# A change to a kernel

A Trainium2 kernel in raw Bass. Each change is traced through the code before it is run; then its result is given, and at the end why.

## The inputs

From the reference program:

~~~python
kernel_name = 'mk_macaron_d1_jaxref_r8_591c04'
~~~

The reference program's inputs, by name, type and shape:

~~~text
L0_attn_x: float32 [4, 512, 128]
L0_attn_Wa: float32 [128, 16]
L0_attn_ba: float32 [16]
L0_attn_We: float32 [128, 16]
L0_attn_be: float32 [16]
L0_attn_Wi: float32 [128, 128]
L0_attn_Wo: float32 [128, 128]
L0_attn_Wv: float32 [128, 128]
L0_attn_Wout: float32 [128, 128]
L0_attn_chi: float32 [16]
L0_attn_beta_p: float32 [16]
L0_attn_iv_p: float32 [16]
L0_attn_ov_p: float32 [16]
L0_ffn_gate_w: float32 [128, 8]
L0_ffn_Wg: float32 [8, 128, 256]
L0_ffn_Wu: float32 [8, 128, 256]
L0_ffn_Wd: float32 [8, 256, 128]
~~~

## The kernel

This version passes the check below. Parts that the changes do not touch are left out, as marked.

~~~python
import math
from contextlib import ExitStack
import concourse.bass as bass
from concourse import mybir
P = 128
F32 = mybir.dt.float32
F32R = mybir.dt.float32r
F16 = mybir.dt.float16
BF16 = mybir.dt.bfloat16
U32 = mybir.dt.uint32
I32 = mybir.dt.int32
ALU = mybir.AluOpType
ACT = mybir.ActivationFunctionType
AX = mybir.AxisListType
LOWEST = -3.0e38
LN_EPS = 1e-5
SUM_EPS = 1e-8
class Steps:
    def __init__(self, eng, sem, turn=0, per=0):
        self.eng, self.sem, self.before, self.n, self.per = eng, sem, turn * per, 0, per
    def did(self, ins):
        self.n += 1
        ins.then_inc(self.sem, 1)
    def settle(self):
        self.eng.wait_ge(self.sem, self.before + self.n)
    def end_turn(self):
        assert self.n == self.per, (self.n, self.per)
def macaron_block(nc, x_in, Wa, ba, We, be, Wi, Wo, Wv, Wout, chi, beta_p, iv_p, ov_p, gate_w, Wg, Wu, Wd, out):
    B, S, D = x_in.shape
    H = Wa.shape[1]
    DH = D // H
    E, _, I = Wg.shape
    K = max(1, int(S / E * 2))
    C = S // P
    CL = C // 2
    T = B * C
    BE = B * E
    MI = I // P
    G = 4
    HG = H // G
    PARTS = 4
    ROWS = PARTS * DH
    TILE = P // 2
    MAX_ROW = TILE - 1
    PAIRS = HG // 2
    VW = 32
    SCORE_SCALE = 1.0 / math.sqrt(DH)
    assert D == P and K == P and S == 512 and DH == 8 and H == 16 and MI == 2 and E == 8 and BE == 32
    with ExitStack() as ctx:
        def sb(name, shape, dt=F32):
            return ctx.enter_context(nc.sbuf_tensor(name, shape, dt))
        def sem(name):
            return ctx.enter_context(nc.semaphore(name))
# ... lines 54 to 58 left out
        earlier = sb("earlier", [P, P], F16)
# ... lines 60 to 139 left out
        parts_dram = nc.dram_tensor("parts_dram", [2, B, H, DH, PARTS, S], F32, kind="Internal").ap()
        k_rows_dram = nc.dram_tensor("k_rows_dram", [TILE - ROWS, G * PAIRS * S], F32, kind="Internal").ap()
        ps = ctx.enter_context(nc.psum_tensor("ps", [P, 8, 512], F32))
# ... lines 143 to 152 left out
        def by(n, name):
            return [sem(f"{name}{i}") for i in range(n)]
        dve_norm, var_ready, std_ready = by(3, "dve_norm"), by(3, "var_ready"), by(3, "std_ready")
        xn_ready, xn_turned, xnT_ready = by(3, "xn_ready"), by(3, "xn_turned"), by(3, "xnT_ready")
# ... lines 157 to 173 left out
        scatter_ready = by(2, "scatter_ready")
        scatter_done = by(2, "scatter_done")
        scattered, moeT_ready = by(2, "scattered"), by(2, "moeT_ready")
        moe_turned, x_added = by(2, "moe_turned"), by(2, "x_added")
        qk_projected, qk_hi_ready, qk_lo_ready = sem("qk_projected"), sem("qk_hi_ready"), sem("qk_lo_ready")
        hi_stored, lo_stored = ([by(2, f"{name}_stored{u}_") for u in range(2)] for name in ("hi", "lo"))
        vae_projected, vae_ready = sem("vae_projected"), sem("vae_ready")
        gate_exp_ready, gate_one_ready, gates_ready = sem("gate_exp_ready"), sem("gate_one_ready"), sem("gates_ready")
        swap_ready, wout_swapped, dve_rot, act_rot, rot_ready = (
            sem("swap_ready"), sem("wout_swapped"), sem("dve_rot"), sem("act_rot"), sem("rot_ready"))
        stacks_loaded, max_rows_loaded = by(G, "stacks_loaded"), by(G, "max_rows_loaded")
        max_scores_ready = sem("max_scores_ready")
        max_taken = sem("max_taken")
        max_turned, max_rows_ready = sem("max_turned"), sem("max_rows_ready")
        scores_ready = sem("scores_ready")
        probs_ready = sem("probs_ready")
        probs_used = sem("probs_used")
        values_ready = sem("values_ready")
        heads_copied = sem("heads_copied")
        heads_turned = sem("heads_turned")
        dve_heads = sem("dve_heads")
        heads_normed = sem("heads_normed")
        combined_turned, combinedT_ready = sem("combined_turned"), sem("combinedT_ready")
        attention_out, x_attended = sem("attention_out"), sem("x_attended")
        RING = 3
        head_starts = [(hidden_ready[l], MI) for l in range(2)] + [(weighted_ready[l], 1) for l in range(2)] + [
            (scatter_done[l], 2) for l in range(2)] + [
            (max_taken, RING), (scores_ready, 1), (probs_ready, RING), (probs_used, C), (heads_copied, 1),
            (heads_turned, 2), (heads_normed, 1)]
        MAX_UNITS = HG * C
        EXP_UNITS = C * HG
        STACK_DMAS = 2 * 2 * 16
        def ring_bank(step, u):
            return (MAX_UNITS * step + u) % RING
        def max_unit(u):
            return u // HG, (u + 1) % HG
        def ring_wait(n, step, u, first_step):
            return n * MAX_UNITS + (u + 1 + (RING - 1 if step == first_step and u == 0 else 0))
        TURN_BANK, OUT_BANK = (0, 0, 0, 4), (1, 1, 1, 5)
        HEADS_AT, TURN_AT = 3, 4
        NORM_AT = 9
        def after(i, o, per, more=0):
            return i * (2 * per) + (per * o + more)
        def pick_bank(n):
            return 2 + 2 * (n % 3)
        block = ctx.enter_context(nc.Block())
        @block.sync
        def _(sp):
            for b in range(B):
                sp.dma_start(x[:, b * C:(b + 1) * C, :], x_in[b].rearrange("(c p) d -> p c d", p=P)).then_inc(x_loaded[b], 16)
            sp.dma_start(gate_sb[:], gate_w).then_inc(gate_loaded, 16)
            def load_expert(l, e, u):
                sp.dma_start(w_gu[:, u:u + 1, 0, :], Wg.rearrange("e d i -> d e i")[:, bass.ds(e, 1), :]).then_inc(expert_loaded[l][u], 16)
                sp.dma_start(w_gu[:, u:u + 1, 1, :], Wu.rearrange("e d i -> d e i")[:, bass.ds(e, 1), :]).then_inc(expert_loaded[l][u], 16)
                sp.dma_start(wd_sb[:, u:u + 1], Wd.rearrange("e (m p) d -> p e m d", p=P)[:, bass.ds(e, 1)]).then_inc(expert_loaded[l][u], 16)
            load_expert(0, 0, 0)
            load_expert(0, 1, 1)
            for dst, src in ((wi_sb[:], Wi), (wo_sb[:], Wo), (wvae_sb[:, 0:D], Wv), (wvae_sb[:, D:D + H], Wa),
                             (wvae_sb[:, D + H:], We), (wout_sb[:], Wout),
                             (bias_row[:, D:D + H], ba.rearrange("(a h) -> a h", a=1).broadcast_to([P, H])),
                             (bias_row[:, D + H:], be.rearrange("(a h) -> a h", a=1).broadcast_to([P, H]))):
                sp.dma_start(dst, src).then_inc(attn_weights_loaded, 16)
            for n, param in enumerate((beta_p, iv_p, ov_p, chi)):
                each_row = param.rearrange("(h r a) -> h r a", r=1, a=1).broadcast_to([H, DH, 1])
                sp.dma_start(head_params[:, n:n + 1], each_row).then_inc(attn_weights_loaded, 16)
            sp.wait_ge(consts_made, 7)
            quarter_rows = k_rows_dram.rearrange("r (q n t) -> (r q) n t", q=4, t=S // 2)
            sp.dma_start(quarter_rows, zeros[:].bitcast(F32).unsqueeze(1).broadcast_to([P, 4, S // 2])).then_inc(k_rows_stored, 16)
            sp.wait_ge(k_rows_stored, 16)
            sp.wait_ge(ones_row_made, 1)
            sp.dma_start(k_rows_dram[TILE - ROWS - 1:TILE - ROWS].rearrange("r (a t) -> r a t", t=64),
                         ones_row[:].unsqueeze(1).broadcast_to([1, G * PAIRS * S // 64, 64])).then_inc(k_rows_stored, 16)
            def load_experts(l):
                with sp.Fori(1, E // 2) as i:
                    for u in range(2):
                        sp.wait_ge(down_done[l], 2 * i + (u - 1))
                        load_expert(l, 2 * i + u, u)
            load_experts(0)
            def store_parts(b):
                for half, (parts, ready, stored) in enumerate(((part_hi, qk_hi_ready, hi_stored), (part_lo, qk_lo_ready, lo_stored))):
                    for qk in range(2):
                        blocks = parts_dram[qk, b].rearrange("h d (m n) t -> m n (h d) t", m=2)
                        sp.wait_ge(ready, 2 * b + qk + 1)
                        twice = blocks[half] if qk == 0 else blocks[:, half]
                        sp.dma_start(twice.rearrange("n r t -> r n t"),
                                     parts[:, b % 2, qk, :].bitcast(F32).unsqueeze(1).broadcast_to([P, 2, S])).then_inc(stored[b % 2][qk], 16)
            def load_stacks(b, g):
                for qk, stack in enumerate((q_stack, k_stack)):
                    rows = parts_dram[qk].rearrange("b (g pp jj) d a t -> g jj b (d a) pp t", g=G, pp=PAIRS)
                    for jj in range(2):
                        sp.dma_start(stack[TILE * jj:TILE * jj + ROWS, g].bitcast(F32),
                                     rows[g, jj, bass.ds(b, 1)].squeeze(0)).then_inc(stacks_loaded[g], 16)
            def load_max_rows(n, g):
                sp.wait_ge(max_rows_ready, n + 1)
                for jj in range(2):
                    row = q_stack[TILE * jj + MAX_ROW:TILE * jj + TILE, g]
                    sp.dma_start(row.bitcast(F32).rearrange("r pp (c t) -> r (pp c) t", c=C),
                                 max_rows[2 * C * jj:2 * C * (jj + 1), g % 2, :].bitcast(F32)).then_inc(max_rows_loaded[g], 16)
# ... lines 272 to 309 left out
        def _(pool):
# ... lines 311 to 332 left out
            def attention_constants():
                nc.gpsimd.memset(bias_row[:, 0:D], 0.0).then_inc(pool_consts, 1)
                nc.gpsimd.memset(v_ext[:], 0.0).then_inc(pool_consts, 1)
                pool.wait_ge(pool_consts, 4)
                nc.gpsimd.memset(v_ext[:, :, :, :, DH + 1:DH + 2], 1.0).then_inc(attention_consts, 1)
            def halves(l):
                for b in range(B):
                    t = slice(b * C, (b + 1) * C)
                    pool.wait_ge(xn_ready[2 * l], C * (b + 1))
                    nc.gpsimd.tensor_copy(xn_hi[:, t], xn[:, t]).then_inc(pool_halves[l], 1)
                    pool.wait_ge(pool_halves[l], b + 1)
                    nc.gpsimd.tensor_tensor(xn_lo[:, t], xn[:, t], xn_hi[:, t], ALU.subtract).then_inc(halves_ready[l], 1)
            def affinity_parts(l):
# ... lines 346 to 349 left out
                sources = (aff, rest[:, 0], rest[:, 1])
                done = 0
                for n in range(3):
                    for cl in range(CL):
                        last = nc.gpsimd.tensor_copy(parts[:, cl, :, :, 2 + n], sources[n][:, cl])
                        last.then_inc(pool_facts[l] if n < 2 else facts_ready[l], 1)
                    if n < 2:
                        done += CL
                        pool.wait_ge(pool_facts[l], done)
                        for cl in range(CL):
                            nc.gpsimd.tensor_tensor(rest[:, n, cl], sources[n][:, cl], parts[:, cl, :, :, 2 + n], ALU.subtract).then_inc(pool_facts[l], 1)
                        done += CL
                        pool.wait_ge(pool_facts[l], done)
            def split_weights(l):
                def split(i, o):
                    u = o % 2
                    pool.wait_ge(w_hi_ready[l], after(i, o, 1, 1))
                    nc.gpsimd.tensor_tensor(w_lo[:, u].rearrange("p k i -> p (k i)"), w_gu[:, u].rearrange("p k i -> p (k i)"),
                                            w_hi[:, u].rearrange("p k i -> p (k i)").bitcast(F32), ALU.subtract).then_inc(w_lo_ready[l], 1)
                split(0, 0)
                split(0, 1)
                with pool.Fori(0, E // 2 - 1) as i:
                    for o in (2, 3):
                        split(i, o)
# ... lines 374 to 379 left out
            def extend_values(b):
                for g in range(G):
                    if not isinstance(b, int):
                        pool.wait_ge(probs_used, b * (C * G) + (C * (g - G) + 2 * C))
                    heads = slice(g * HG, (g + 1) * HG)
                    ex = expression[:, bass.ds(b * C, C), heads].unsqueeze(3)
                    v = vae[:, bass.ds(b * C, C), g * HG * DH:(g + 1) * HG * DH].rearrange("p c (j d) -> p c j d", d=DH)
                    nc.gpsimd.tensor_tensor(v_ext[:, g, :, :, 0:DH], v, ex.broadcast_to([P, C, HG, DH]), ALU.mult).then_inc(values_ready, 1)
                    nc.gpsimd.tensor_copy(v_ext[:, g, :, :, DH:DH + 1], ex).then_inc(values_ready, 1)
# ... lines 389 to 395 left out
        def _(act):
            def root(n, b):
                t = slice(b * C, (b + 1) * C)
                act.wait_ge(var_ready[n], C * (b + 1))
                nc.scalar.activation(std[:, t], mean_var[:, t, 1], ACT.Sqrt, bias=norm_eps[:]).then_inc(std_ready[n], 1)
            def copy_xnT(n, b):
                act.wait_ge(xn_turned[n], b + 1)
                nc.scalar.copy(xnT[:, b, :], ps[:, b, :]).then_inc(xnT_ready[n], 1)
            def rotation():
                act.wait_ge(attn_weights_loaded, 16 * 12)
                nc.scalar.activation(hp[:, 0:3], head_params[:, 0:3], ACT.Exp, scale=-1.0).then_inc(act_rot, 1)
                nc.scalar.activation(hp[:, 3:4], head_params[:, 3:4], ACT.Tanh).then_inc(act_rot, 1)
                act.wait_ge(rot_ready, 1)
                nc.scalar.activation(hp[:, 10:12], hp[:, 8:10], ACT.Sin).then_inc(act_rot, 1)
            def round_weights(l, i, o):
                u = o % 2
                act.wait_ge(expert_loaded[l][u], 48 * i + 48 * (o // 2) + 48)
                if o > 1:
                    act.wait_ge(gate_up_done[l], after(i, o, 2 * MI, -2 * MI))
                nc.scalar.copy(w_hi[:, u].rearrange("p k i -> p (k i)"), w_gu[:, u].rearrange("p k i -> p (k i)")).then_inc(w_hi_ready[l], 1)
            def route(l):
# ... lines 417 to 422 left out
                for n in range(2 * B):
                    b, first = n // 2, 4 * (n % 2)
                    act.wait_ge(gathered[l], n + 1)
                    for k, picked in enumerate((picked_hi, picked_lo)):
                        nc.scalar.copy(picked[:, first:first + 4, b, :],
                                       ps[:, pick_bank(n) + k, :].rearrange("p (e s) -> p e s", e=4)).then_inc(picked_ready[l], 1)
            def experts(l):
                def silus(i, o):
                    for m in range(MI):
                        act.wait_ge(gate_up_done[l], after(i, o, 2 * MI, 2 * m + 1))
                        act.wait_ge(hidden_ready[l], after(i, o, MI, m + 1))
                        nc.scalar.activation(silu[:, m, :], ps[:, 4 + 2 * m, :], ACT.Silu).then_inc(silu_ready[l], 1)
                def copy_down(i, o):
                    act.wait_ge(down_done[l], after(i, o, 1, 1))
                    nc.scalar.copy(down_out[:], ps[:, 6, :]).then_inc(down_copied[l], 1)
# ... lines 438 to 457 left out
            def copy_qk_hi(b):
                for qk in range(2):
                    act.wait_ge(qk_projected, 2 * b + qk + 1)
                    if b >= 2:
                        act.wait_ge(hi_stored[b % 2][qk], 16 * (b // 2))
                    nc.scalar.copy(part_hi[:, b % 2, qk, :], ps[:, 4 + qk, :]).then_inc(qk_hi_ready, 1)
            def copy_max_rows(n, slot):
                act.wait_ge(max_turned, n + 1)
                nc.scalar.copy(max_rows[:, slot, :], ps[0:HG * C, 7, 0:P]).then_inc(max_rows_ready, 1)
            root(1, 0)
            copy_xnT(1, 0)
            root(1, 1)
            copy_qk_hi(0)
            root(1, 2)
            copy_xnT(1, 1)
            copy_xnT(1, 2)
            root(1, 3)
            copy_qk_hi(1)
            copy_xnT(1, 3)
            copy_qk_hi(2)
            copy_qk_hi(3)
            copy_max_rows(0, 0)
            act.wait_ge(vae_ready, T // 2)
            nc.scalar.activation(gate_exp, vae[:, :, D:], ACT.Exp, scale=-1.0).then_inc(gate_exp_ready, 1)
            def copy_heads(n, slot):
                act.wait_ge(probs_used, n * C + 2 * C)
                act.wait_ge(heads_turned, n + 1)
                nc.scalar.copy(heads_out[:, slot, :], ps[:, 6, :]).then_inc(heads_copied, 1)
            def attend(b, step, has_before, has_next):
                n, g = b * G + step, step % G
                for u in range(EXP_UNITS):
                    act.wait_ge(scores_ready, n * EXP_UNITS + (u + 2))
                    if u % HG == 0:
                        act.wait_ge(probs_used, n * C + (u // HG + 1))
                    nc.scalar.activation(probs[:, u // HG, u % HG, :], ps[:, RING + ring_bank(step, u), :],
                                         ACT.Exp, scale=SCORE_SCALE).then_inc(probs_ready, 1)
                    if u == 2 and has_next:
                        copy_max_rows(n + 1, (g + 1) % 2)
                    if u == HEADS_AT and has_before:
                        copy_heads(n - 1, (g - 1) % 2)
            attend(0, 0, False, True)
            with act.Fori(0, B - 1) as b:
                for step in range(1, G + 1):
                    attend(b, step, True, True)
            for step in range(1, G):
                attend(B - 1, step, True, step < G - 1)
            for b in range(B - 1):
                root(2, b)
            copy_heads(B * G - 1, 1)
            copy_xnT(2, 0)
            copy_xnT(2, 1)
            root(2, B - 1)
            copy_xnT(2, 2)
            copy_xnT(2, 3)
            route(1)
            experts(1)
        @block.vector
        def _(dve):
            def norm_stats(n, b, steps):
                tiles = range(b * C, (b + 1) * C)
                for t in tiles:
                    steps.did(nc.vector.bn_stats(out=stats[:, t, :], in_=x[:, t, :]))
                steps.settle()
                for t in tiles:
                    nc.vector.bn_aggr(out=mean_var[:, t, :], in_=stats[:, t, :]).then_inc(var_ready[n], 1)
            def norm_apply(n, b, steps):
                t0 = slice(b * C, (b + 1) * C)
                dve.wait_ge(std_ready[n], b + 1)
                steps.did(nc.vector.reciprocal(rstd[:, t0], std[:, t0]))
                steps.settle()
                for t in range(b * C, (b + 1) * C):
                    nc.vector.tensor_scalar(xn[:, t, :], x[:, t, :], mean_var[:, t, 0:1], rstd[:, t:t + 1],
                                            ALU.subtract, ALU.mult).then_inc(xn_ready[n], 1)
            def rotation_angles(steps):
# ... lines 532 to 535 left out
                for s in range(2):
                    nc.vector.tensor_copy(swapped[:, :, s], straight[:, :, 1 - s]).then_inc(swap_ready, 1)
                steps.did(nc.vector.tensor_scalar(row_i[:, 1:2], row_i[:, 0:1], 4, None, ALU.bitwise_and))
                dve.wait_ge(act_rot, 2)
                steps.did(nc.vector.tensor_scalar(hp[:, 0:3], hp[:, 0:3], 1.0, None, ALU.add))
                steps.settle()
                steps.did(nc.vector.tensor_scalar(hp[:, 15:16], row_i[:, 1:2], -0.5, 1.0, ALU.mult, ALU.add))
# ... lines 543 to 548 left out
                steps.settle()
                nc.vector.tensor_scalar(hp[:, 9:10], hp[:, 7:8], math.pi / 2, None, ALU.add).then_inc(rot_ready, 1)
            def rotation_rows(steps):
                steps.did(nc.vector.tensor_tensor(hp[:, 12:13], hp[:, 5:6], hp[:, 6:7], ALU.mult))
# ... lines 553 to 559 left out
                steps.did(nc.vector.tensor_tensor(hp[:, 14:15], hp[:, 14:15], hp[:, 15:16], ALU.mult))
                steps.did(nc.vector.tensor_scalar(w_rot[:], wout_sb[:], hp[:, 13:14], None, ALU.mult))
                steps.settle()
                dve.wait_ge(wout_swapped, 1)
# ... lines 564 to 632 left out
            def experts(l):
                def make_place(i, o):
                    u = o % 2
                    dve.wait_ge(scatter_done[l], after(i, o, 1, 1))
                    for b in range(B):
                        nc.vector.tensor_scalar(place[:, u, b, :], token_row[:], indexT[:, b, bass.ds(2 * i + o, 1)], None,
                                                ALU.is_equal).then_inc(place_ready[l], 1)
                def gate_times_up(i, o):
                    u = o % 2
                    for m in range(MI):
                        dve.wait_ge(silu_ready[l], after(i, o, MI, m + 1))
                        dve.wait_ge(gate_up_done[l], after(i, o, 2 * MI, 2 * m + 2))
                        nc.vector.tensor_tensor(hidden[:, u, m, :], silu[:, m, :], ps[:, 5 - m, :], ALU.mult).then_inc(hidden_ready[l], 1)
                def weigh(i, o, before=True):
                    u = o % 2
                    dve.wait_ge(down_turned[l], after(i, o, 1, 1))
                    if before:
                        dve.wait_ge(scatter_ready[l], after(i, o, 2))
                    nc.vector.tensor_tensor(weighted[:], ps[:, 7, :].rearrange("p (b d) -> p b d", b=B),
                                            gateT[:, :, bass.ds(2 * i + o, 1)].broadcast_to([P, B, D]), ALU.mult).then_inc(weighted_ready[l], 1)
                    dve.wait_ge(weighted_ready[l], after(i, o, 1, 2))
                    dve.wait_ge(scatter_done[l], after(i, o, 1, 1))
                    nc.vector.tensor_copy(wy_hi[:, u], weighted[:]).then_inc(scatter_ready[l], 1)
                    dve.wait_ge(scatter_ready[l], after(i, o, 2, 1))
                    nc.vector.tensor_tensor(wy_lo[:, u], weighted[:], wy_hi[:, u].bitcast(F32), ALU.subtract).then_inc(scatter_ready[l], 1)
# ... lines 658 to 660 left out
                gate_times_up(0, 1)
                weigh(0, 0, before=False)
                make_place(0, 1)
                with dve.Fori(0, E // 2 - 1) as i:
# ... lines 665 to 669 left out
            def add_moe(l, b):
                dve.wait_ge(moe_turned[l], b + 1)
                xs = x[:, b * C:(b + 1) * C, :].rearrange("p c d -> p (c d)")
                nc.vector.tensor_tensor(xs, xs, ps[:, 4 + b, :], ALU.add).then_inc(x_added[l], 1)
            def take_max(n, step, u):
                g = step % G
                qt, j = max_unit(u)
                dve.wait_ge(max_scores_ready, n * MAX_UNITS + (u + 1))
                col = 2 * (j % 2) + j // 2
                nc.vector.tensor_reduce(neg_max[:, g, col, qt:qt + 1], ps[:, ring_bank(step, u), :], AX.X, ALU.max, negate=True).then_inc(max_taken, 1)
            def take_maxima(n, units):
                for u in units:
                    take_max(n, n, u)
            steps = Steps(dve, dve_norm[0])
            for b in range(B):
# ... lines 685 to 689 left out
            route(0)
            experts(0)
            def split_qk_lo(b):
                for qk in range(2):
                    dve.wait_ge(qk_hi_ready, 2 * b + qk + 1)
                    if b >= 2:
                        dve.wait_ge(lo_stored[b % 2][qk], 16 * (b // 2))
                    nc.vector.tensor_tensor(part_lo[:, b % 2, qk, :], ps[:, 4 + qk, :], part_hi[:, b % 2, qk, :].bitcast(F32),
                                            ALU.subtract).then_inc(qk_lo_ready, 1)
            def add_bias(b):
                for w in range(2):
                    n = 2 * b + w
                    dve.wait_ge(vae_projected, n + 1)
                    nc.vector.tensor_tensor(vae[:, 2 * n:2 * n + 2, :], ps[:, 6 + w, 0:2 * (D + 2 * H)].rearrange("p (t f) -> p t f", t=2),
                                            bias_row[:].unsqueeze(1).broadcast_to([P, 2, D + 2 * H]), ALU.add).then_inc(vae_ready, 1)
            steps = Steps(dve, dve_norm[1])
            add_moe(0, 0)
            for b in range(B):
                dve.wait_ge(x_added[0], b + 1)
                norm_stats(1, b, steps)
                if b < B - 1:
                    add_moe(0, b + 1)
                    norm_apply(1, b, steps)
                if b == B - 2:
                    split_qk_lo(0)
            norm_apply(1, B - 1, steps)
            dve.wait_ge(attention_consts, 1)
            add_bias(0)
            split_qk_lo(1)
            add_bias(1)
            split_qk_lo(2)
            add_bias(2)
            take_maxima(0, range(MAX_UNITS))
            split_qk_lo(3)
            take_maxima(1, range(MAX_UNITS // 2))
            add_bias(3)
            take_maxima(1, range(MAX_UNITS // 2, MAX_UNITS))
            dve.wait_ge(gate_exp_ready, 1)
            nc.vector.tensor_scalar(gate_one, gate_exp, 1.0, None, ALU.add).then_inc(gate_one_ready, 1)
            dve.wait_ge(gate_one_ready, 1)
            nc.vector.reciprocal(expression[:], gate_one[:, :, H:]).then_inc(gates_ready, 1)
            nc.vector.tensor_scalar(z_weight[:], gate_one[:, :, 0:H], SUM_EPS, None, ALU.mult).then_inc(gates_ready, 1)
            dve.wait_ge(gates_ready, 2)
            def norm_heads(b, g, steps, between=lambda: None):
                n = b * G + g
                dve.wait_ge(heads_turned, n + 3)
                o = ps[:, 7, :].rearrange("p (c j w) -> p c j w", c=C, j=HG)
                zw = z_weight[:, bass.ds(b * C, C), g * HG:(g + 1) * HG]
                steps.did(nc.vector.tensor_tensor(den_a[:], o[:, :, :, DH + 1], zw, ALU.mult))
                between()
                steps.settle()
                steps.did(nc.vector.tensor_tensor(den_b[:], o[:, :, :, DH], den_a[:], ALU.add))
                between()
                steps.settle()
                steps.did(nc.vector.reciprocal(den_r[:], den_b[:]))
                between()
                steps.settle()
                dst = combined[:, bass.ds(b * C, C), g * HG * DH:(g + 1) * HG * DH].rearrange("p c (j d) -> p c j d", j=HG)
                nc.vector.tensor_tensor(dst, o[:, :, :, 0:DH], den_r[:].unsqueeze(3).broadcast_to([P, C, HG, DH]),
                                        ALU.mult).then_inc(heads_normed, 1)
            def attend(b, step, steps, has_max):
                n = b * G + step
                units = iter(range(MAX_UNITS) if has_max else ())
                def take(count):
                    for _ in range(count):
                        u = next(units, None)
                        if u is not None:
                            take_max(n + 2, step + 2, u)
                take(NORM_AT)
                if step > 0:
                    norm_heads(b, step - 1, steps, lambda: take(1))
                take(MAX_UNITS)
            attend(0, 0, None, True)
            with dve.Fori(0, B - 1) as b:
                steps = Steps(dve, dve_heads, b, 3 * G)
                for step in range(1, G + 1):
                    attend(b, step, steps, True)
                steps.end_turn()
            def copy_combined(b):
                dve.wait_ge(combined_turned, b + 1)
                nc.vector.tensor_copy(combinedT[:, b, :], ps[:, TURN_BANK[b], :]).then_inc(combinedT_ready, 1)
            def add_attention(b):
                dve.wait_ge(attention_out, b + 1)
                xs = x[:, b * C:(b + 1) * C, :].rearrange("p c d -> p (c d)")
                nc.vector.tensor_tensor(xs, xs, ps[:, OUT_BANK[b], :], ALU.add).then_inc(x_attended, 1)
                dve.wait_ge(x_attended, b + 1)
                norm_stats(2, b, norm_steps)
            steps = Steps(dve, dve_heads, B - 1, 3 * G)
            norm_steps = Steps(dve, dve_norm[2])
            attend(B - 1, 1, steps, True)
            copy_combined(0)
            add_attention(0)
            copy_combined(1)
            norm_heads(B - 1, 1, steps)
            add_attention(1)
            copy_combined(2)
            add_attention(2)
            norm_heads(B - 1, 2, steps)
            norm_apply(2, 0, norm_steps)
            norm_heads(B - 1, 3, steps)
            copy_combined(3)
            norm_apply(2, 1, norm_steps)
            add_attention(3)
            norm_apply(2, 2, norm_steps)
            norm_apply(2, 3, norm_steps)
            route(1)
            experts(1)
            for b in range(B):
                add_moe(1, b)
        @block.tensor
        def _(pe):
            def chunk(c):
                return slice(c * P, (c + 1) * P)
            def turn_xn(n, b):
                for c in range(C):
                    pe.wait_ge(xn_ready[n], C * b + c + 1)
                    last = nc.tensor.transpose(ps[:, b, chunk(c)], xn[:, C * b + c, :], ident[:])
                last.then_inc(xn_turned[n], 1)
            def logits(l, b):
                pe.wait_ge(xnT_ready[2 * l], b + 1)
                for c in range(C):
                    col = ((c % CL * 2 + c // CL) * B + b) * E
                    last = nc.tensor.matmul(ps[:, 4, col:col + E], xnT[:, b, chunk(c)], gate_sb[:], start=True, stop=True)
                last.then_inc(logits_ready[l], 1)
            def route(l):
                pe.wait_ge(affinity_ready[l], 1)
                for cl in range(CL):
                    last = nc.tensor.transpose(ps[0:2 * BE, 5, chunk(cl)], affinity[:, cl].rearrange("p h b e -> p (h b e)"), ident[:])
                last.then_inc(affinity_turned[l], 1)
                if l == 0:
                    pe.wait_ge(swap_ready, 2)
                    pe.wait_ge(attn_weights_loaded, 16 * 12)
                    nc.tensor.matmul(ps[:, 7, 0:D], swap_rows[:], wout_sb[:], start=True, stop=True).then_inc(wout_swapped, 1)
                pe.wait_ge(threshold_ready[l], 1)
# ... lines 824 to 827 left out
                nc.tensor.matmul(before[:, :, 0:1], earlier[:], marks[:, :, 0:1], start=True, stop=True, skip_group_check=True)
                nc.tensor.matmul(before[:, :, 1:C + 1], ones[:], marks[:], start=True, stop=False, skip_group_check=True)
                nc.tensor.matmul(before[:, :, 1:C], earlier[:], marks[:, :, 1:C], start=False, stop=False, skip_group_check=True)
                for lag in range(2, C + 1):
                    last = nc.tensor.matmul(before[:, :, lag:C + 1], ones[:], marks[:, :, 0:C + 1 - lag], start=False, stop=lag == C, skip_group_check=True)
                last.then_inc(marks_counted[l], 1)
                if l == 0:
# ... lines 835 to 854 left out
            def experts(l):
                pe.wait_ge(picked_ready[l], 4 * B)
                def gate_up(i, o):
# ... lines 858 to 860 left out
                    def product(bank, k, cols):
                        nc.tensor.matmul(ps[:, bank, :], w_hi[:, u, k, cols], tokens_hi, start=True, stop=False)
                        nc.tensor.matmul(ps[:, bank, :], w_hi[:, u, k, cols], tokens_lo, start=False, stop=False)
                        nc.tensor.matmul(ps[:, bank, :], w_lo[:, u, k, cols], tokens_hi, start=False, stop=True).then_inc(gate_up_done[l], 1)
                    for m in range(MI):
                        cols = slice(m * P, (m + 1) * P)
                        if m == 1 and o > 0:
                            pe.wait_ge(down_copied[l], after(i, o, 1))
                        product(4 + 2 * m, 0, cols)
# ... lines 870 to 872 left out
                def down(i, o):
                    u = o % 2
                    pe.wait_ge(hidden_ready[l], after(i, o, MI, 2 * MI))
                    for m in range(MI):
                        last = nc.tensor.matmul(ps[:, 6, :], wd_sb[:, u, m, :], hidden[:, u, m, :], start=(m == 0), stop=(m == MI - 1))
                    last.then_inc(down_done[l], 1)
                def turn_down(i, o):
                    pe.wait_ge(down_copied[l], after(i, o, 1, 1))
                    pe.wait_ge(weighted_ready[l], after(i, o, 1, 1))
                    for b in range(B):
                        last = nc.tensor.transpose(ps[:, 7, chunk(b)], down_out[:, chunk(b)], ident[:])
                    last.then_inc(down_turned[l], 1)
                def scatter(i, o, final):
                    u = o % 2
                    pe.wait_ge(place_ready[l], after(i, o, B, B))
                    pe.wait_ge(scatter_ready[l], after(i, o, 2, 2))
                    for b in range(B):
                        nc.tensor.matmul(ps[:, b, :], wy_hi[:, u, b, :], place[:, u, b, :], start=False, stop=False, skip_group_check=True)
                        last = nc.tensor.matmul(ps[:, b, :], wy_lo[:, u, b, :], place[:, u, b, :], start=False, stop=final, skip_group_check=True)
                        if final:
                            last.then_inc(scattered[l], 1)
                    if not final:
                        last.then_inc(scatter_done[l], 1)
                gate_up(0, 0)
# ... lines 897 to 902 left out
                with pe.Fori(0, E // 2 - 1) as i:
                    for o in (1, 2):
                        down(i, o)
                        gate_up(i, o + 1)
                        turn_down(i, o)
                        scatter(i, o - 1, False)
                down(0, E - 1)
                turn_down(0, E - 1)
                scatter(0, E - 2, False)
                scatter(0, E - 1, True)
                pe.wait_ge(weighted_ready[l], E + 1)
# ... lines 914 to 926 left out
            experts(0)
            def project_qk(b):
                pe.wait_ge(xnT_ready[1], b + 1)
                if b == 0:
                    pe.wait_ge(x_added[0], 2)
                for qk, w in enumerate((wi_sb, wo_sb)):
                    if b > 0:
                        pe.wait_ge(qk_lo_ready, 2 * (b - 1) + qk + 1)
                    nc.tensor.matmul(ps[:, 4 + qk, :], w[:], xnT[:, b, :], start=True, stop=True).then_inc(qk_projected, 1)
            def project_vae(b):
                pe.wait_ge(xnT_ready[1], b + 1)
                if b == 0:
                    pe.wait_ge(x_added[0], B)
                for w in range(2):
                    if b > 0:
                        pe.wait_ge(vae_ready, 2 * (b - 1) + w + 1)
                    if b == 3 and w == 1:
                        pe.wait_ge(max_rows_ready, 1)
                    for c in range(2):
                        f = slice(c * (D + 2 * H), (c + 1) * (D + 2 * H))
                        last = nc.tensor.matmul(ps[:, 6 + w, f], xnT[:, b, chunk(2 * w + c)], wvae_sb[:], start=True, stop=True)
                    last.then_inc(vae_projected, 1)
            turn_xn(1, 0)
            project_qk(0)
            turn_xn(1, 1)
            turn_xn(1, 2)
            project_vae(0)
            project_qk(1)
            project_vae(1)
            turn_xn(1, 3)
            project_qk(2)
            project_vae(2)
            def max_scores(n, step, u):
                g = step % G
                qt, j = max_unit(u)
                rows, pp = slice(TILE * (j % 2), TILE * (j % 2) + MAX_ROW), j // 2
                pe.wait_ge(max_taken, ring_wait(n, step, u, 3))
                nc.tensor.matmul(ps[:, ring_bank(step, u), :], q_stack[rows, g, pp, chunk(qt)], k_stack[rows, g, pp, :],
                                 start=True, stop=True).then_inc(max_scores_ready, 1)
            def turn_max(n, g, normed):
                pe.wait_ge(max_taken, n * MAX_UNITS + (MAX_UNITS + RING))
                if normed is not None:
                    pe.wait_ge(heads_normed, normed)
                of_heads = neg_max[:, g].rearrange("p h c -> p (h c)")
                nc.tensor.transpose(ps[0:HG * C, 7, 0:P], of_heads, ident[:]).then_inc(max_turned, 1)
            def scores(n, step, u):
                g, c, j = step % G, u // HG, u % HG
                pe.wait_ge(probs_ready, ring_wait(n, step, u, 1))
                rows, pp = slice(TILE * (j % 2), TILE * (j % 2) + TILE), j // 2
                nc.tensor.matmul(ps[:, RING + ring_bank(step, u), :], k_stack[rows, g, pp, chunk(c)], q_stack[rows, g, pp, :],
                                 start=True, stop=True).then_inc(scores_ready, 1)
            def products(n, g, c):
                pe.wait_ge(probs_ready, n * EXP_UNITS + (HG * c + HG + RING))
                if c == 0:
                    pe.wait_ge(values_ready, 2 * n + 2)
                    pe.wait_ge(heads_copied, n + 1)
                for j in range(HG):
                    last = nc.tensor.matmul(ps[32 * j:32 * j + 32, 6, :], v_ext[:, g, c, j, :], probs[:, c, j, :],
                                            start=(c == 0), stop=(c == C - 1))
                last.then_inc(probs_used, 1)
            def turn_heads(n, g, rows):
                pe.wait_ge(heads_copied, n + 2)
                pe.wait_ge(max_rows_ready, rows)
                pe.wait_ge(heads_normed, n + 1)
                for qt in range(C):
                    last = nc.tensor.transpose(ps[:, 7, chunk(qt)], heads_out[:, g % 2, chunk(qt)], ident[:])
                last.then_inc(heads_turned, 1)
            def attend(b, step, first=False, last_batch=False):
                g, n = step % G, b * G + step
                pe.wait_ge(max_rows_loaded[g], (b + step // G) * 32 + 32)
                has_max = not last_batch or step < 2
                if has_max:
                    pe.wait_ge(stacks_loaded[(g + 2) % G], (b + (step + 2) // G) * STACK_DMAS + STACK_DMAS)
                has_next = not last_batch or step < G - 1
                for k in range(MAX_UNITS // 2):
                    scores(n, step, 2 * k)
                    if has_max:
                        max_scores(n + 2, step + 2, 2 * k)
                    scores(n, step, 2 * k + 1)
                    if has_max:
                        max_scores(n + 2, step + 2, 2 * k + 1)
                    if k == 0 and has_next:
                        turn_max(n + 1, (g + 1) % G, None if first else n)
                    if last_batch and step > 1:
                        done = 2 * (step - 2) + k // 4
                        if k % 4 == 0 and done < B - 1:
                            turn_combined(done)
                        if k % 4 == 2 and done < B - 1:
                            project_out(done)
                    if k == 1 and not first:
                        products(n - 1, (g - 1) % G, C - 1)
                    if k in (3, 5, 7):
                        products(n, g, k // 2 - 1)
                    if not first and k == TURN_AT:
                        turn_heads(n - 1, g - 1, n + (2 if has_next else 1))
            def first_maxima(n, units):
                pe.wait_ge(stacks_loaded[n], STACK_DMAS)
                for u in units:
                    max_scores(n, n, u)
            pe.wait_ge(xnT_ready[1], B)
            pe.wait_ge(k_rows_filled, 32)
            first_maxima(0, range(RING))
            project_qk(3)
            first_maxima(0, range(RING, MAX_UNITS))
            pe.wait_ge(vae_ready, 2 * 3)
            turn_max(0, 0, None)
            first_maxima(1, range(MAX_UNITS // 2))
            project_vae(3)
            first_maxima(1, range(MAX_UNITS // 2, MAX_UNITS))
            pe.wait_ge(vae_ready, 2 * B)
            pe.wait_ge(qk_lo_ready, 2 * B)
            attend(0, 0, first=True)
            with pe.Fori(0, B - 1) as b:
                for step in range(1, G + 1):
                    attend(b, step)
            def turn_combined(b):
                pe.wait_ge(heads_normed, G * (b + 1) + 1)
                if 0 < b < B - 1:
                    pe.wait_ge(combinedT_ready, b)
                for c in range(C):
                    last = nc.tensor.transpose(ps[:, TURN_BANK[b], chunk(c)], combined[:, C * b + c, :], ident[:])
                last.then_inc(combined_turned, 1)
            def project_out(b):
                pe.wait_ge(combinedT_ready, b + 1)
                if 0 < b < B - 1:
                    pe.wait_ge(x_attended, b)
                for c in range(C):
                    last = nc.tensor.matmul(ps[:, OUT_BANK[b], chunk(c)], combinedT[:, b, chunk(c)], w_rot[:], start=True, stop=True)
                last.then_inc(attention_out, 1)
            for step in range(1, G):
                attend(B - 1, step, last_batch=True)
            products(B * G - 1, G - 1, C - 1)
            turn_heads(B * G - 1, G - 1, B * G)
            turn_xn(2, 0)
            turn_combined(3)
            project_out(3)
            turn_xn(2, 1)
            pe.wait_ge(x_attended, B)
            logits(1, 0)
            turn_xn(2, 2)
            logits(1, 1)
            turn_xn(2, 3)
            logits(1, 2)
            logits(1, 3)
            route(1)
            experts(1)
_INS = ["L0_attn_x", "L0_attn_Wa", "L0_attn_ba", "L0_attn_We", "L0_attn_be", "L0_attn_Wi", "L0_attn_Wo", "L0_attn_Wv",
        "L0_attn_Wout", "L0_attn_chi", "L0_attn_beta_p", "L0_attn_iv_p", "L0_attn_ov_p", "L0_ffn_gate_w", "L0_ffn_Wg",
        "L0_ffn_Wu", "L0_ffn_Wd"]
_OUTS = [((4, 512, 128), "float32")]
def kernel(**inputs):
# ... lines 1078 to 1080 left out
    from concourse.bass_utils import run_bass_kernel_spmd as _run
    nc = _bacc.Bacc("TRN2", target_bir_lowering=False, num_devices=1)
    arrays, args = {}, []
    for name in _INS:
        a = _np.ascontiguousarray(inputs[name])
        arrays[f"in_{name}_dram"] = a
        args.append(nc.dram_tensor(f"in_{name}_dram", a.shape, _mybir.dt.from_np(a.dtype), kind="ExternalInput").ap())
    for i, (shape, dtype) in enumerate(_OUTS):
        dt = _mybir.dt.from_np(_np.dtype(dtype))
        args.append(nc.dram_tensor(f"out_{i}_dram", shape, dt, kind="ExternalOutput").ap())
    macaron_block(nc, *args)
    r = _run(nc, [arrays], core_ids=[0])
    got = tuple(r.results[0][f"out_{i}_dram"] for i in range(len(_OUTS)))
    return got[0]
~~~

## The check

Each version is built for the chip and then run in the instruction-level simulator with its race detector on. The run must end, and the outputs must be finite and agree with the reference within bounds. A version can fail by a data race, a semaphore race, a deadlock, NaN or inf, wrong values, a read of memory that it has not written, or a refusal by the build. The simulator fills memory that was never written with NaN and refuses most reads of bytes that still belong to an earlier tile.

## Change 1, to the kernel above

~~~diff
--- before.py
+++ after.py
@@ -207,11 +207,17 @@
             return (MAX_UNITS * step + u) % RING
         def max_unit(u):
             return u // HG, (u + 1) % HG
-        def ring_wait(n, step, u, first_step):
-            return n * MAX_UNITS + (u + 1 + (RING - 1 if step == first_step and u == 0 else 0))
+        def ring_wait(n, step, u, first_step, first=0):
+            return n * MAX_UNITS + (u + 1 + (RING - 1 if step == first_step and u == first else 0))
         TURN_BANK, OUT_BANK = (0, 0, 0, 4), (1, 1, 1, 5)
-        HEADS_AT, TURN_AT = 3, 4
-        NORM_AT = 9
+        HEADS_AT, TURN_AT, TURN_MAX_AT = 3, 2, 4
+        NORM_AT = 6
+        LATE = MAX_UNITS // 2
+        TURN_COMBINED_AT = {(2, 5): 0, (3, 0): 1, (3, 4): 2}
+        PROJECT_AT = {(2, 7): 0, (3, 2): 1, (3, 6): 2}
+        def units_beside(n, step, late=True, early=True):
+            return ([(n + 1, step + 1, u) for u in range(LATE, MAX_UNITS)] if late else []) + (
+                [(n + 2, step + 2, u) for u in range(LATE)] if early else [])
         def after(i, o, per, more=0):
             return i * (2 * per) + (per * o + more)
         def pick_bank(n):
@@ -491,7 +497,7 @@
                         act.wait_ge(probs_used, n * C + (u // HG + 1))
                     nc.scalar.activation(probs[:, u // HG, u % HG, :], ps[:, RING + ring_bank(step, u), :],
                                          ACT.Exp, scale=SCORE_SCALE).then_inc(probs_ready, 1)
-                    if u == 2 and has_next:
+                    if u == 2 * TURN_MAX_AT + 2 and has_next:
                         copy_max_rows(n + 1, (g + 1) % 2)
                     if u == HEADS_AT and has_before:
                         copy_heads(n - 1, (g - 1) % 2)
@@ -723,7 +729,6 @@
             split_qk_lo(3)
             take_maxima(1, range(MAX_UNITS // 2))
             add_bias(3)
-            take_maxima(1, range(MAX_UNITS // 2, MAX_UNITS))
             dve.wait_ge(gate_exp_ready, 1)
             nc.vector.tensor_scalar(gate_one, gate_exp, 1.0, None, ALU.add).then_inc(gate_one_ready, 1)
             dve.wait_ge(gate_one_ready, 1)
@@ -747,23 +752,23 @@
                 dst = combined[:, bass.ds(b * C, C), g * HG * DH:(g + 1) * HG * DH].rearrange("p c (j d) -> p c j d", j=HG)
                 nc.vector.tensor_tensor(dst, o[:, :, :, 0:DH], den_r[:].unsqueeze(3).broadcast_to([P, C, HG, DH]),
                                         ALU.mult).then_inc(heads_normed, 1)
-            def attend(b, step, steps, has_max):
+            def attend(b, step, steps, early=True):
                 n = b * G + step
-                units = iter(range(MAX_UNITS) if has_max else ())
+                units = iter(units_beside(n, step, early=early))
                 def take(count):
                     for _ in range(count):
-                        u = next(units, None)
-                        if u is not None:
-                            take_max(n + 2, step + 2, u)
+                        unit = next(units, None)
+                        if unit is not None:
+                            take_max(*unit)
                 take(NORM_AT)
                 if step > 0:
                     norm_heads(b, step - 1, steps, lambda: take(1))
                 take(MAX_UNITS)
-            attend(0, 0, None, True)
+            attend(0, 0, None)
             with dve.Fori(0, B - 1) as b:
                 steps = Steps(dve, dve_heads, b, 3 * G)
                 for step in range(1, G + 1):
-                    attend(b, step, steps, True)
+                    attend(b, step, steps)
                 steps.end_turn()
             def copy_combined(b):
                 dve.wait_ge(combined_turned, b + 1)
@@ -776,15 +781,15 @@
                 norm_stats(2, b, norm_steps)
             steps = Steps(dve, dve_heads, B - 1, 3 * G)
             norm_steps = Steps(dve, dve_norm[2])
-            attend(B - 1, 1, steps, True)
+            attend(B - 1, 1, steps)
+            attend(B - 1, 2, steps, early=False)
             copy_combined(0)
             add_attention(0)
             copy_combined(1)
-            norm_heads(B - 1, 1, steps)
             add_attention(1)
+            norm_heads(B - 1, 2, steps)
             copy_combined(2)
             add_attention(2)
-            norm_heads(B - 1, 2, steps)
             norm_apply(2, 0, norm_steps)
             norm_heads(B - 1, 3, steps)
             copy_combined(3)
@@ -960,7 +965,7 @@
                 g = step % G
                 qt, j = max_unit(u)
                 rows, pp = slice(TILE * (j % 2), TILE * (j % 2) + MAX_ROW), j // 2
-                pe.wait_ge(max_taken, ring_wait(n, step, u, 3))
+                pe.wait_ge(max_taken, ring_wait(n, step, u, 2, LATE))
                 nc.tensor.matmul(ps[:, ring_bank(step, u), :], q_stack[rows, g, pp, chunk(qt)], k_stack[rows, g, pp, :],
                                  start=True, stop=True).then_inc(max_scores_ready, 1)
             def turn_max(n, g, normed):
@@ -994,31 +999,32 @@
             def attend(b, step, first=False, last_batch=False):
                 g, n = step % G, b * G + step
                 pe.wait_ge(max_rows_loaded[g], (b + step // G) * 32 + 32)
-                has_max = not last_batch or step < 2
-                if has_max:
-                    pe.wait_ge(stacks_loaded[(g + 2) % G], (b + (step + 2) // G) * STACK_DMAS + STACK_DMAS)
-                has_next = not last_batch or step < G - 1
+                late, early = not last_batch or step < G - 1, not last_batch or step < 2
+                has_next = late
+                units = iter(units_beside(n, step, late, early))
+                def max_product():
+                    unit = next(units, None)
+                    if unit is not None:
+                        max_scores(*unit)
                 for k in range(MAX_UNITS // 2):
+                    if k == LATE // 2 and early:
+                        pe.wait_ge(stacks_loaded[(g + 2) % G], (b + (step + 2) // G) * STACK_DMAS + STACK_DMAS)
                     scores(n, step, 2 * k)
-                    if has_max:
-                        max_scores(n + 2, step + 2, 2 * k)
+                    max_product()
                     scores(n, step, 2 * k + 1)
-                    if has_max:
-                        max_scores(n + 2, step + 2, 2 * k + 1)
-                    if k == 0 and has_next:
-                        turn_max(n + 1, (g + 1) % G, None if first else n)
-                    if last_batch and step > 1:
-                        done = 2 * (step - 2) + k // 4
-                        if k % 4 == 0 and done < B - 1:
-                            turn_combined(done)
-                        if k % 4 == 2 and done < B - 1:
-                            project_out(done)
+                    max_product()
+                    if not first and k == TURN_AT:
+                        turn_heads(n - 1, g - 1, n + 1)
+                    if k == TURN_MAX_AT and has_next:
+                        turn_max(n + 1, (g + 1) % G, None if first else n + 1)
+                    if last_batch and (step, k) in TURN_COMBINED_AT:
+                        turn_combined(TURN_COMBINED_AT[step, k])
+                    if last_batch and (step, k) in PROJECT_AT:
+                        project_out(PROJECT_AT[step, k])
                     if k == 1 and not first:
                         products(n - 1, (g - 1) % G, C - 1)
                     if k in (3, 5, 7):
                         products(n, g, k // 2 - 1)
-                    if not first and k == TURN_AT:
-                        turn_heads(n - 1, g - 1, n + (2 if has_next else 1))
             def first_maxima(n, units):
                 pe.wait_ge(stacks_loaded[n], STACK_DMAS)
                 for u in units:
@@ -1032,7 +1038,6 @@
             turn_max(0, 0, None)
             first_maxima(1, range(MAX_UNITS // 2))
             project_vae(3)
-            first_maxima(1, range(MAX_UNITS // 2, MAX_UNITS))
             pe.wait_ge(vae_ready, 2 * B)
             pe.wait_ge(qk_lo_ready, 2 * B)
             attend(0, 0, first=True)
~~~

### Trace

1. The hunks, in order.
 - `ring_wait` gains `first=0`. New constants: `TURN_AT` 4→2, `TURN_MAX_AT`=4, `NORM_AT` 9→6, `LATE`=8, two placement maps and `units_beside`.
 - ACT `attend`: `copy_max_rows(n + 1, ...)` moves from u=2 to u=10 (bank 7, `max_rows`).
 - DVE: `take_maxima(1, 8..15)` is removed. `attend` takes units of n+1 (8..15), then n+2 (0..7). In the tail, `attend(B - 1, 2, early=False)` is added and `norm_heads(B-1, 1)` and `(B-1, 2)` move.
 - PE: `max_scores` calls `ring_wait(n, step, u, 2, LATE)`. `attend` moves the stack wait to k=4, `turn_heads` to k=2 (rows n+1) and `turn_max` to k=4 (normed n+1). `turn_combined` and `project_out` move to mapped places. `first_maxima(1, 8..15)` is removed.

2. Do PE and DVE walk the same unit list? PE issues n=0 units 0..15 and n=1 units 0..7, and DVE takes the same 24. `attend(0,0)` on both adds (1,1,8..15) and (2,2,0..7). Loop trip b=0, step=1 (n=1) adds (2,2,8..15) and (3,3,0..7). Trip b=2, step=4 (n=12) adds (13,5,8..15) and (14,6,0..7). Tail: (3,1), n=13, adds (14,2,8..15) and (15,3,0..7); (3,2) adds (15,3,8..15) on PE by `late = step < 3`, `early = step < 2`, and on DVE by `early=False`. At (3,3) PE's list is empty and DVE calls no attend. The total is 256 on both, in ascending global index, so `max_scores_ready` n*16+u+1 fits.

3. Ring banks are (16*step+u)%3. Does the loop back edge break the rotation? The last units of a trip, step 6 u=5,6,7, are 101, 102, 103: banks 2, 0, 1. The next trip starts at step 2 u=8: 40, 41, 42: banks 1, 2, 0. Unit 40 reuses the bank of the unit just before it. `step == first_step and u == first` with (2, 8) adds RING-1=2. With the head start of 3 on `max_taken`, the wait requires every earlier unit to be taken. Unit 41 reuses the bank of 101, three places back, which the ordinary wait covers. From `attend(0,0)` into the loop, 39→40 is continuous, and the extra wait is merely stricter. The loop exit into (3,1) again starts at step 2 u=8. Then 55→56 is continuous. The ring closes.

4. Bank 7 passes between `turn_heads`, `norm_heads`, `turn_max` and `copy_max_rows`. Take attend n.
 - At k=2, `turn_heads(n - 1, g - 1, n + 1)` waits `max_rows_ready` >= n+1, that is copies 0..n, the last made in attend n-1 at u=10. It waits `heads_normed` >= n, with head start 1: norms 0..n-2.
 - `norm_heads` n-1 waits `heads_turned` >= n+2, with head start 2: n turns.
 - At k=4, `turn_max` waits `heads_normed` >= n+1: n norms, so norm n-1 has finished reading bank 7.
 - Then `copy_max_rows(n+1)` waits `max_turned` >= n+2, and the next `turn_heads` waits for that copy.
 - For `first`, normed is None. Bank 7's last user is `project_vae(3)`, and `pe.wait_ge(vae_ready, 2 * B)` precedes the attend.
 So PE, ACT and DVE never meet in bank 7.

5. Does the new interleaving deadlock inside attend n?
 - PE issues max units 0..5 in k=0..2, then `turn_heads`. DVE takes exactly `NORM_AT`=6 and then needs that turn, so it is not waiting for a later unit.
 - `turn_heads` needs `heads_copied` >= n+1, that is `copy_heads(n-1)` at ACT u=3. Scores 3 is issued at k=1, and `products(n - 1, ..., C - 1)` at k=1 gives 4n products, meeting `probs_used` >= 4n+4 with head start 4.
 - DVE's norm takes units 6, 7, 8 between its operations. PE issues 6 and 7 at k=3, and 8 and 9 at k=4 before `turn_max`. Unit 9 needs unit 6 taken, which follows the norm's first operation. So the norm can end and `turn_max` gets both waits: unit 15 of n+1 is local unit 7, already issued.
 - ACT reaches u=10 only after scores 10 at k=5, after `turn_max`, so its wait is met by earlier PE work.
 There is no cycle.

6. Are the max operands in place? `stacks_loaded[(g + 2) % G]` now stands at k=4, just before local unit 8, the first of n+2. Local units 0..7 use n+1's stack, waited for in the previous attend (n=1 in `first_maxima`, n=15 in attend(3,1)). `load_max_rows` writes row 63, while max products read rows 0..62. `neg_max` for n+2 lies in another g than the one `turn_max` reads. The `max_rows` slot for n+1 was last read by the load for n-1, for which PE waited at attend n-1's `max_rows_loaded`, before turning n+1.

7. SP's reuse of the stacks lies in left-out lines (272 to 309). The stack of n is last read by scores(n); its max products now end in attend n-1, still before that. If SP's gate counts that score work, it stays sufficient. The stack is needed no earlier than before, and `load_max_rows` only becomes ready later in the same attend. Whether the gate counts something the shift alters cannot be seen.

8. Tail, PE against DVE. `turn_combined(0)` at (2,5) writes bank 0, where unit 63 of the ring (n=15, u=15) was read by DVE. `turn_max(15)` at (2,4) waits `max_taken` >= 15*16+19=259, that is all 256 units taken, so banks 0 and 1 are free. It also waits `heads_normed` >= 15, that is norms 0..13. DVE supplies norm 13 inside `attend(B - 1, 2)`, before `copy_combined(0)`.
 - `project_out(0)` (2,7) needs `combinedT_ready` 1; add_attention(0) follows.
 - `turn_combined(1)` (3,0) needs `combinedT_ready` 1; `project_out(1)` (3,2) needs `x_attended` 1 and copy 2.
 - `turn_heads(14)` precedes `project_out(1)` at k=2 and needs norms 0..13. DVE's norm 14 comes after add_attention(1), which that `project_out` feeds.
 - `turn_combined(2)` (3,4) needs copy 2; `project_out(2)` (3,6) needs `x_attended` 2.
 - Final `turn_heads(15)` needs `heads_normed` >= 16, that is norm 14, which is done.
 DVE's order is consistent with every wait.

9. `Steps` counts: each norm does 3 operations with 3 settles. Loop turns hold 4 norms, 12 = `per`. The tail starts at `before`=36 and its norms run in order 12, 13, 14, 15. Norm 12 is in attend(3,1) and norm 13 in attend(3,2), so none is doubled or dropped. In `take`, exhausted lists return None and do nothing.

10. The removed prelude units: DVE goes from `add_bias(3)` to the gate. ACT's `gate_exp` needs `vae_ready` 8 and `copy_max_rows(0)`, both independent of units 8..15. No new operand kind or dtype appears. The Trainium skill's PSUM page asks that engines be kept apart by bank × quadrant; the waits of steps 3, 4 and 8 do so.

11. No fault was found. The riskiest access is `turn_combined(0)` in bank 0 right after the late maxima, closed by `turn_max`'s `MAX_UNITS + RING` wait. Next is the ring's back edge, closed by `ring_wait(n, step, u, 2, LATE)`. The remaining doubt is SP's unseen gate. The forecast is a pass.

Verdict before the run: it passes the check (chance of passing: 88 in 100).

### Result

The version passed the check. It also gave the right result on a Trainium2 chip.

## Why change 1 passed

A near version failed with a data race:

~~~text
PsumBankConflict: PSUM bank conflict (core 0): DVE READ(ps) and the earlier PE WRITE(ps) both use PSUM bank 7, partitions 0-31, and nothing orders them: the earlier instruction is PE instruction #605 and engine DVE is only synchronized with PE instructions through #602.
Prior Instruction I-3761 :  PE Matmult wait:S[heads_normed]>=R[PE_tmp_3637] out=[dt.float32@ps_set+3584:[[4096, 16], [1, 128]]] in=[dt.float32@ident_set:[[128, 128], [1, 128]], dt.float32@neg_max_set+32:[[64, 128], [1, 16]]] start_tensor_calc=True stop_tensor_calc=True is_transpose=True tile_size=(128, 32) tile_position=(0, 0)  update:S[max_turned]++1
[cut]
~~~

From that version to this one:

~~~diff
--- before.py
+++ after.py
@@ -1017,5 +1017,5 @@
                         turn_heads(n - 1, g - 1, n + 1)
                     if k == TURN_MAX_AT and has_next:
-                        turn_max(n + 1, (g + 1) % G, None if first else n)
+                        turn_max(n + 1, (g + 1) % G, None if first else n + 1)
                     if last_batch and (step, k) in TURN_COMBINED_AT:
                         turn_combined(TURN_COMBINED_AT[step, k])
~~~

The change reverses the order in bank 7. In attend n, `turn_heads(n - 1, g - 1, n + 1)` now writes the bank at k=2, and `turn_max` writes it at k=4. DVE's `norm_heads` reads `o = ps[:, 7, :]` from its first operation to its fourth (the third, the reciprocal, does not read it), so `turn_max` must wait for that norm.

`heads_normed` starts at 1. `None if first else n + 1` therefore demands n finished norms, 0 to n-1, and the last is the norm reading this attend's `turn_heads` result. The old value `n` demands only norms 0 to n-2. That fitted the earlier order, where `turn_max` stood at k=0, before `turn_heads`.

The near version differs only in that argument. Its message names a PE transpose waiting on `heads_normed`, reading `neg_max_set`, updating `max_turned`: this is `turn_max`, unordered with a DVE READ in bank 7, partitions 0-31, likely one of the norm's reads. The rule is the message's own bank conflict; the PSUM page likewise asks for ordering by bank × quadrant.

The longer wait does not deadlock: DVE needs six max units before the norm, issued by k=2, and units 6 to 8 during it, all issued before `turn_max`. The next `turn_heads`, in attend n+1, waits for `max_rows_ready` >= n+2, which keeps ACT's copy n+1 safe.

The trace in hindsight. Step 4 decided it, with the count "n norms, so norm n-1 has finished reading bank 7"; step 5 showed the wait can be met.

Step 3 is false in "Unit 41 reuses the bank of 101, three places back": the order is 101, 102, 103, 40, 41, so it is four back, and the ordinary wait still covers it. Step 6 is incomplete in "load_max_rows writes row 63, while max products read rows 0..62": it writes rows 63 and 127, and the products read 0..62 or 64..126; the separation holds.

Step 7 rested on left-out SP lines; the pass reports no fault from that gate in this run.

To carry over. When two writers of one PSUM bank swap order around a reader, recount each writer's wait with the semaphore's head start, and check that the later writer now waits for the reader of the earlier one's data.
